# A change to a kernel

A Trainium2 kernel in raw Bass. Each change is traced through the code before it is run; then its result is given, and at the end why.

## The inputs

The reference program's inputs, by name, type and shape:

~~~text
x: float32 [32, 64, 256]
ctx_2048: float32 [32, 64, 256]
mask_BxS2_bk0: bool [32, 64]
g_xattn: float32 [2]
g_ffn: float32 [2]
L0_xattn_Wh: float32 [2, 128, 128]
L0_xattn_wg_w: float32 [256, 256]
L0_xattn_wo_w: float32 [256, 256]
L0_xattn_gn_gamma: float32 [256]
L0_xattn_gn_beta: float32 [256]
L0_ffn_gate_w: float32 [32, 256]
L0_ffn_bias_corr: float32 [32]
L0_ffn_up_w: float32 [32, 128, 256]
L0_ffn_down_w: float32 [32, 256, 128]
L0_ffn_shared_up_w: float32 [512, 256]
L0_ffn_shared_down_w: float32 [256, 512]
L1_ffn_w_gate: float32 [1024, 256]
L1_ffn_w_up: float32 [1024, 256]
L1_ffn_w_down: float32 [256, 1024]
L1_ffn_ln_weight: float32 [1024]
~~~

## The kernel

This version passes the check below. Parts that the changes do not touch are left out, as marked.

~~~python
from contextlib import ExitStack
import concourse.bass as bass
import numpy as np
from concourse import mybir
F32 = mybir.dt.float32
F16 = mybir.dt.float16
BF16 = mybir.dt.bfloat16
U32 = mybir.dt.uint32
I32 = mybir.dt.int32
U8 = mybir.dt.uint8
ALU = mybir.AluOpType
ACT = mybir.ActivationFunctionType
AX = mybir.AxisListType
P = 128
B, S, D = 32, 64, 256
T = B * S
NT = T // P
NP = NT // 2
K = D // P
H, HD = 2, 128
E, G, TOPG, TOPK, CAP = 32, 8, 4, 4, 128
HS = 512
NHS = HS // P
I = 1024
NI = I // P
# ... lines 26 to 31 stand in the diff
RA, RA_MASK = 25, 22
RA_STARTS = (0, 1, 2, 6, 7, 9, 11, 12, 13, 14, 15, 17, 19, 20, 21, 23, 24)
RB = 17
RB_STARTS = (0, 2, 4, 6)
class Item:
    def __init__(self, c, j=None):
        self.c, self.j, self.slot = c, j, c % 2
    def at(self, per=1, plus=0):
        if self.j is None:
            return self.c * per + plus
        assert self.c * per + plus >= 0
        return self.j * (2 * per) + (self.c * per + plus)
    def below(self, n):
        return self.j is None and self.c < n
def run_steps(eng, n, stages):
    top = max(lag for lag, _ in stages)
    first = top + 2
    turns = 0
    def step(t):
        for lag, stage in stages:
# ... lines 52 to 62 left out
def slot_free(done, i, per=1):
    return [] if i.below(2) else [(done, i.at(per, -per))]
def free(done, i, per=1, plus=0):
    return [] if i.below(1) else [(done, i.at(per, plus))]
# ... lines 67 to 70 left out
def build(nc, a, out):
    with ExitStack() as ctx:
        def sb(name, shape, dt=F32):
            return ctx.enter_context(nc.sbuf_tensor(name, shape, dt))
        def sem(name):
            return ctx.enter_context(nc.semaphore(name))
        psum = ctx.enter_context(nc.psum_tensor("psum", [P, 8, 512], F32))
        xn_dram = nc.dram_tensor("xn_dram", (T, D), F32, kind="Internal").ap()
        ye_dram = nc.dram_tensor("ye_dram", (E * CAP, D), F32, kind="Internal").ap()
        ident = sb("ident", [P, P])
# ... lines 81 to 87 left out
        sel = sb("sel", [2, P], BF16)
        mhalf = sb("mhalf", [P, 4])
        mround = sb("mround", [P, 1])
# ... lines 91 to 109 left out
        wdown = sb("wdown", [P, 1])
# ... lines 111 to 114 left out
        ctx_all = sb("ctx_all", [P, NT, D])
        ctxT_all = sb("ctxT_all", [P, K, T])
# ... lines 117 to 119 left out
        gath = big[:, 0, :].rearrange("p (s r d) -> p s r d", s=2, r=8)
        wraw = big[:, :, :].rearrange("p a n -> p (a n)")[:, 2 * NT * D - 3 * K * I:].rearrange("p (w n) -> p w n", w=3)
        bn = sb("bn", [P, 2, 2, 6])
        mv = sb("mv", [P, 2, 2, 2])
        ve = sb("ve", [P, 2, 2])
        rs = sb("rs", [P, 2, 2])
        sh = sb("sh", [P, 2, 2])
        bnx = sb("bnx", [P, 2, 2, 6])
        mvx = sb("mvx", [P, 2, 2, 2])
        vex = sb("vex", [P, 2, 2])
        rsx = sb("rsx", [P, 2, 2])
        shx = sb("shx", [P, 2, 2])
        xn = sb("xn", [P, 2, 2, D])
        xnT = sb("xnT", [P, 2, K, 2 * P])
        zr = sb("zr", [P, 2, 2, D])
        tr = sb("tr", [P, 2, K, 2 * P])
# ... lines 136 to 168 left out
        wk_all = sb("wk_all", [P, NT, TOPK])
        dst_all = sb("dst_all", [P, NT, TOPK], I32)
# ... lines 171 to 173 left out
        h2T = tr
        yr = rh[:, :, 0:2 * D].rearrange("p s (t d) -> p s t d", t=2)
# ... lines 176 to 178 left out
        psumr = sb("psumr", [P, 2, 2])
        prec = sb("prec", [P, 2, 2])
# ... lines 181 to 207 stand in the diff
        c_ctx = sem("ctx_in")
        c_w2 = sem("phase2_weights_in")
        c_w3 = sem("expert_weights_in")
        c_w4 = sem("ffn_weights_in")
# ... lines 212 to 219 stand in the diff
        gram_ps, gram_sb = sem("gram_ps"), sem("gram_sb")
        st1, rs1, xh1 = sem("stats1"), sem("rstd1"), sem("normed1")
# ... lines 222 to 225 left out
        am, at, bd = sem("a_matrix"), sem("a_transposed"), sem("a_blocks")
# ... lines 227 to 235 left out
        t3 = [sem(f"xe_transposed{e}") for e in range(2)]
        xeT3, u3, hr3 = sem("xeT_copied"), sem("h_ready"), sem("h_relu")
# ... lines 238 to 250 stand in the diff
        wait_values = {e.engine: [e.alloc_register(f"wait_value{n}") for n in range(4)]
                       for e in (nc.scalar, nc.vector, nc.gpsimd)}
        def hold(eng, *waits):
            waits = [(s, v) for s, v in waits if not isinstance(v, int) or v > 0]
            if eng.engine in wait_values and any(not isinstance(v, int) for _, v in waits):
                regs = iter(wait_values[eng.engine])
                values = []
                for _, v in waits:
                    if not isinstance(v, int):
                        reg = next(regs)
                        eng.reg_mov(reg, v)
                        v = reg
                    values.append(v)
                eng.wait_ge(half_ok, 1)
                waits = [(s, v) for (s, _), v in zip(waits, values)]
            for s, v in waits:
                eng.wait_ge(s, v)
# ... lines 268 to 271 left out
        def xt(i, t):
            return x_all[:, bass.ds(i.at(2, t), 1), :].rearrange("p a d -> p (a d)")
        def bank(b, *shape):
            v = psum[:, b, :]
            if len(shape) == 2:
                return v.rearrange("p (a b) -> p a b", a=shape[0])
            return v
        block = ctx.enter_context(nc.Block())
        @block.sync
        def _(sp):
            for name, t in (("whT", whT), ("wh", wh)):
                sp.dma_start(t[:, :, :], a[name]).then_inc(c_in, 16)
            sp.dma_start(ident[:, :], a["c_ident"]).then_inc(c_in, 16)
            sp.dma_start(dn[:, :, :], a["c_dn"]).then_inc(c_in, 16)
# ... lines 286 to 288 left out
            for i in range(2):
                sp.dma_start(x_all[:, tiles(Item(i)), :], xv[:, tiles(Item(i)), :]).then_inc(c_x[i], 16)
            with sp.Fori(0, (NP - 2) // 2) as j:
                for k in range(2):
                    i = Item(2 + k, j)
                    hold(sp, (c_x[k], i.at(8, -8 * k)))
                    sp.dma_start(x_all[:, tiles(i), :], xv[:, tiles(i), :]).then_inc(c_x[k], 16)
            sp.wait_ge(v1, NP // 2)
            for name, t in (("wg", wg), ("wo", wo), ("gateT", gateT), ("shup", shup), ("shdn", shdn), ("gnp", gnp)):
                sp.dma_start(t[:, :, :], a[name]).then_inc(c_w2, 16)
            for name, t in (("c_tri", tri), ("c_iota_c", iota_c), ("c_iota_e", iota_e), ("c_tokid", tokid)):
                sp.dma_start(t[:, :], a[name]).then_inc(c_w2, 16)
            sp.dma_start(biasc[:, :], a["bias"].to_broadcast([P, E])).then_inc(c_w2, 16)
            sp.wait_ge(v1, NP)
            sp.dma_start(upT[:, :, :, :], a["upT"]).then_inc(c_w3, 16)
            sp.dma_start(dnT[:, :, :], a["dnT"]).then_inc(c_w3, 16)
            sp.dma_start(ctx_all[:, :, :], cv).then_inc(c_ctx, 16)
            sp.dma_start(ctxT_all[:, :, :], ctv).then_inc(c_ctx, 16)
            xnv = xn_dram.rearrange("(n p) d -> p n d", p=P)
            def store_xn(i, s):
                hold(sp, (xn2, i.at(2, 2)))
                sp.dma_start(xnv[:, tiles(i), :], xn[:, s, :, :]).then_inc(xnst[s], 16)
            run_steps(sp, NP - 1, [(0, store_xn)])
            sp.wait_ge(o2, NP)
            sp.wait_ge(w2, NP)
            for n, name in enumerate(("w_gate", "w_up", "w_down")):
                sp.dma_start(wraw[:, n, :], a[name]).then_inc(c_w4, 16)
            store_xn(Item(NP - 1), (NP - 1) % 2)
            yev = ye_dram.rearrange("(e c) d -> c e d", c=CAP)
            def store_ye(i, s):
                hold(sp, (yc3, i.at(1, 1)))
                sp.dma_start(yev[:, tiles(i), :], yr[:, s, :, :]).then_inc(yst[s], 16)
            run_steps(sp, NG, [(0, store_ye)])
            sp.wait_ge(yc3, NG)
# ... lines 323 to 329 stand in the diff
                sp.wait_ge(ost[s], 16 * NP // 2)
        @block.gpsimd
        def _(pl):
            pl.memset(mhalf[:, :], -0.5).then_inc(half_ok, 1)
            pl.dma_start(gates[:, :], a["gates"].to_broadcast([P, 4])).then_inc(gates_in, 16)
            pl.dma_start(msk[:, :, :], a["mask"]).then_inc(mask_in, 16)
            pl.memset(ones[:, :], 1.0)
# ... lines 337 to 342 stand in the diff
            pl.memset(sel[:, :], 1.0).then_inc(half_ok, 1)
            pl.wait_ge(half_ok, 2)
            pl.affine_select(out=sel[:, :], in_=sel[:, :], compare_op=ALU.is_ge, fill=0.0, base=0,
                             pattern=[[1, P]], channel_multiplier=-S).then_inc(half_ok, 1)
            pl.wait_ge(half_ok, 3)
            pl.affine_select(out=sel[:, :], in_=sel[:, :], compare_op=ALU.is_ge, fill=0.0, base=S - 1,
                             pattern=[[-1, P]], channel_multiplier=S).then_inc(half_ok, 1)
            def rstd_shift(stats, val, mvb, veb, rsb, sh, eps, done):
                def stage(i, s):
                    hold(pl, (stats, val(i)))
                    pl.tensor_scalar(veb[:, s, :], mvb[:, s, :, 1], eps, None, ALU.add).then_inc(done, 1)
                    pl.tensor_scalar(sh[:, s, :], mvb[:, s, :, 0], -1.0, None, ALU.mult).then_inc(done, 1)
                    hold(pl, (done, i.at(4, 1)))
                    pl.tensor_tensor(rsb[:, s, :], veb[:, s, :], mhalf[:, 0:2], ALU.pow).then_inc(done, 1)
                    hold(pl, (done, i.at(4, 3)))
                    pl.tensor_tensor(sh[:, s, :], sh[:, s, :], rsb[:, s, :], ALU.mult).then_inc(done, 1)
                return stage
            def rstd(stats, val, mvb, veb, rsb, eps, done):
                def stage(i, s):
                    hold(pl, (stats, val(i)))
                    pl.tensor_scalar(veb[:, s, :], mvb[:, s, :, 1], eps, None, ALU.add).then_inc(done, 1)
                    hold(pl, (done, i.at(2, 1)))
                    pl.tensor_tensor(rsb[:, s, :], veb[:, s, :], mhalf[:, 0:2], ALU.pow).then_inc(done, 1)
                return stage
            run_steps(pl, NP, [(0, rstd(st1, lambda i: i.at(4, 4), mv, ve, rs, LN_EPS, rs1))])
            def route_weights(i, s):
                hold(pl, (ra, i.at(RA, RA)), *free(rb, i, RB))
                pl.tensor_scalar(wden[:, :, :], wden[:, :, :], 1e-20, None, ALU.add).then_inc(wns, 1)
                hold(pl, (wns, i.at(4, 1)))
                pl.tensor_tensor(wrec[:, :, 0], wden[:, :, 0], mone[:, :], ALU.pow).then_inc(wns, 1)
# ... lines 373 to 376 left out
                pl.tensor_scalar(wn[:, :, :], wn[:, :, :], tg[:, 2:3], ROUTE_SCALE, ALU.mult, ALU.mult).then_inc(wns, 1)
# ... lines 378 to 381 left out
            pl.wait_ge(su2, NP)
# ... lines 383 to 389 left out
            for s in range(2):
                pl.wait_ge(xnst[s], 16 * NP // 2)
            def gather_tokens(e):
                def stage(i, s):
                    hold(pl, (tixs[e], i.at(1, 1)), *slot_free(t3[e], i))
                    pl.indirect_dma_start(out=xe[:, s, e, :], out_offset=None, in_=xn_dram[:, :],
                                          in_offset=bass.IndirectOffsetOnAxis(ap=tix[:, s, e:e + 1], axis=0),
                                          bounds_check=T - 1, oob_is_err=False).then_inc(xg[2 * s + e], 16)
                return stage
            run_steps(pl, NG, [(1, gather_tokens(1)), (0, gather_tokens(0))])
# ... lines 400 to 429 stand in the diff
                return act.activation(dst_ap, src, func, **kw).then_inc(done, 1)
            ring = a["ctxT"].rearrange("(k p) t -> p k t", p=P)
            def load_ring(i, s):
                hold(act, *slot_free(s1, i))
# ... lines 434 to 451 left out
            def normalise(rsem, src, s, rsb, sh, done, dest, i, *waits):
                hold(act, (rsem, i.at(4, 4)), *waits)
                for t in range(2):
                    act.activation(dest[:, s, t, :], src(t), ACT.Identity, scale=rsb[:, s, t:t + 1],
                                   bias=sh[:, s, t:t + 1]).then_inc(done, 1)
# ... lines 457 to 461 left out
            def affine(i, s):
                hold(act, (zt2, i.at(1, 1)), *slot_free(wy2, i))
                for k in range(K):
                    ins = act.activation(tr[:, s, k, :], bank(2, K, 2 * P)[:, k, :], ACT.Identity,
                                         scale=gnp[:, 0, k:k + 1], bias=gnp[:, 1, k:k + 1])
# ... lines 467 to 482 left out
            def token_index(e):
                def stage(i, s):
                    hold(act, *slot_free(t3[e], i))
                    act.activation(tix[:, s, e:e + 1], idxf[:, bass.ds(i.at(2, e), 1)], ACT.Copy).then_inc(tixs[e], 1)
                return stage
            def copy_xeT(i, s):
                hold(act, (t3[0], i.at(1, 1)), (t3[1], i.at(1, 1)), *slot_free(u3, i))
                copy_to(xeT[:, s, :, :], bank(2, K, 2 * P), xeT3)
            def square_h(i, s):
                hold(act, (ht3, i.at(1, 1)), *slot_free(yd3, i))
                copy_to(h2T[:, s, 0, :], bank(4)[:, 0:2 * P], h23, ACT.Square)
            act.wait_ge(c_w4, 48)
            for n in range(3):
                act.activation(q_w[:, n, :], wraw[:, n, :], ACT.Abs, accum_out=wabs[:, n:n + 1]).then_inc(wq_a, 1)
# ... lines 497 to 545 stand in the diff
                return pe.matmul(o, l, r, start=first, stop=last, skip_group_check=True)
            pe.wait_ge(half_ok, 4)
            pe.wait_ge(c_in, 16 * 4)
            for h in range(H):
                ins = mm_(bank(0)[:, h * HD:(h + 1) * HD], whT[:, h, :], whT[:, h, :])
# ... lines 551 to 613 left out
            def p2_xt(i, s):
                last = i.j is None and i.c == NP - 1
# ... lines 616 to 635 left out
            def p2_sd(i, s):
                last = i.j is None and i.c == NP - 1
# ... lines 638 to 644 left out
            def p2_pos(i, s):
# ... lines 646 to 651 left out
                mm_(pos[:, E:2 * E], ones[:, :], mcum[:, :], False, True).then_inc(pos2, 1)
# ... lines 653 to 660 left out
            pe.wait_ge(vc1, NP)
# ... lines 662 to 665 left out
                def stage(i, s):
                    hold(pe, (xg[2 * s + e], landed(i, s)), *free(xeT3, i))
                    for k in range(K):
                        ins = pe.transpose(bank(2, K, 2 * P)[:, k, e * P:(e + 1) * P],
                                           xe[:, s, e, k * P:(k + 1) * P], ident[:, :])
                    ins.then_inc(t3[e], 1)
# ... lines 672 to 685 left out
            def p3_d(i, s):
                hold(pe, (h23, i.at(1, 1)), *slot_free(yc3, i))
                for e in range(2):
                    w = dnT[:, bass.ds(i.at(2, e), 1), :]
                    ins = mm_(bank(s, 2, D)[:, e, :], h2T[:, s, 0, e * P:(e + 1) * P],
                              w.rearrange("p a d -> p (a d)"))
                ins.then_inc(yd3, 1)
            pe.wait_ge(wq_a, 3)
            mm_(bank(6)[:, 0:3], onesf[:, :], wabs[:, 0:3]).then_inc(wq_s, 1)
# ... lines 695 to 773 stand in the diff
                def __init__(self, s_, i, per, n=0):
                    self.s, self.i, self.per, self.n = s_, i, per, n
                def __call__(self, ins):
                    self.n += 1
                    return ins.then_inc(self.s, 1)
                def sync(self, but=0):
                    hold(dve, (self.s, self.i.at(self.per, self.n - but)))
                def end(self):
                    assert self.n == self.per, (self.n, self.per)
            def stats(c, src, s, bnb, mvb):
                for t in range(2):
                    c(dve.bn_stats(bnb[:, s, t, :], src(t)))
                for t in range(2):
                    c.sync(1 - t)
                    c(dve.bn_aggr(mvb[:, s, t, :], bnb[:, s, t, :]))
# ... lines 789 to 795 left out
            def normalise(rsem, src, s, i, mvb, rsb, done, dest, *waits):
                hold(dve, (rsem, i.at(2, 2)), *waits)
                for t in range(2):
                    dve.tensor_scalar(dest[:, s, t, :], src(t), mvb[:, s, t, 0:1], rsb[:, s, t:t + 1],
                                      ALU.subtract, ALU.mult).then_inc(done, 1)
            def xtile(i):
                return lambda t: xt(i, t)
# ... lines 803 to 808 left out
            dve.wait_ge(s1, NP)
            dve.tensor_tensor(amat[:, :, 0:S], bank(3)[0:S, 0:H * S].rearrange("p (h t) -> p h t", h=H),
                              dn[:, :, :], ALU.mult).then_inc(am, 1)
            dve.wait_ge(am, 1)
            dve.scalar_tensor_tensor(amat[:, :, S:2 * S], amat[:, :, 0:S], -1.0, amat[:, :, 0:S],
                                     ALU.mult, ALU.max).then_inc(am, 1)
# ... lines 815 to 829 left out
            def wy(i, s):
                hold(dve, (aff, i.at(1, 1)), (w2, i.at(1, 1)), *slot_free(y2, i))
                dve.scalar_tensor_tensor(wyT[:, s, :, :], bank(3, K, 2 * P), 0.0, tr[:, s, :, :],
                                         ALU.max, ALU.mult).then_inc(wy2, 1)
# ... lines 834 to 841 left out
            def shared(i, s):
                hold(dve, (sd2, i.at(1, 1)))
                dve.scalar_tensor_tensor(x_all[:, tiles(i), :], bank(4, 2, D), tg[:, 2:3], x_all[:, tiles(i), :],
                                         ALU.mult, ALU.add).then_inc(sa2, 1)
# ... lines 846 to 933 left out
            def add_slots(i, s):
                hold(dve, (ix2, i.at(1, 1)), *free(ia2, i))
                dve.tensor_tensor(idxf[:, :], bank(1)[:, 2 * E:3 * E], idxf[:, :], ALU.add).then_inc(ia2, 1)
# ... lines 937 to 944 left out
            def relu_h(i, s):
                hold(dve, (u3, i.at(1, 1)), *slot_free(ht3, i))
                dve.tensor_scalar(hr[:, s, 0, :], bank(3)[:, 0:2 * P], 0.0, None, ALU.max).then_inc(hr3, 1)
            def copy_y(i, s):
# ... lines 949 to 954 stand in the diff
            dve.reciprocal(winv[:, :], wmean[:, :]).then_inc(wq_r, 1)
            dve.tensor_scalar(wdown[:, :], wmean[:, 2:3], 1.0 / 127.0, tg[:, 3:4], ALU.mult, ALU.mult).then_inc(wq_r, 1)
            dve.wait_ge(wq_r, 3)
            def ternary(i, s):
                n = K * I // NG
                cols = bass.ds(i.at(n), n)
                v = wraw[:, :, cols]
                c = Chain(wqs, i, 3)
                c(dve.tensor_tensor(v, v, winv[:, :, None].to_broadcast([P, 3, n]), ALU.mult))
                c.sync()
                c(dve.tensor_scalar(v, v, ROUND, ROUND + 1.0, ALU.add, ALU.min))
                c.sync()
# ... lines 967 to 988 stand in the diff
                   .then_inc(mx4, 1)
                hold(dve, (mx4, i.at(2, 1)))
                dve.tensor_scalar(nmx[:, s, :], smx[:, s, :], -SM_SCALE, None, ALU.mult).then_inc(mx4, 1)
            def x3(i, s):
                hold(dve, (ex4, i.at(1, 1)))
                c = Chain(x34, i, 8)
                c(dve.reciprocal(prec[:, s, :], psumr[:, s, :]))
                c.sync()
                c(dve.scalar_tensor_tensor(prt[:, s, :], smx[:, s, :], NEG / 2, prec[:, s, :], ALU.is_gt, ALU.mult))
                c.sync()
                hold(dve, (ro4, i.at(1, 1)))
                for t in range(2):
                    c(dve.scalar_tensor_tensor(xt(i, t), bank(6, 2, D)[:, t, :], prt[:, s, t:t + 1], xt(i, t),
                                               ALU.mult, ALU.add))
# ... lines 1003 to 1019 stand in the diff
                c(dve.reciprocal(qs[:, s, :], qc[:, s, :]))
                c(dve.tensor_tensor(cgu[:, s, :, :], qc[:, s, None, :].to_broadcast([P, 2, 2]),
                                    wmean[:, 0:2, None].to_broadcast([P, 2, 2]), ALU.mult))
                c.end()
# ... lines 1024 to 1072 stand in the diff
    expo = idx[None, :] - idx[:, None]
    d = np.where(expo[None] <= 0, gam[:, None, None] ** np.minimum(expo, 0)[None], np.float32(0)).astype(np.float32)
    d = d / np.sqrt(d.sum(axis=-1))[:, None, :]
# ... lines 1076 to 1083 left out
    def blocks(w, rows=P):
# ... lines 1085 to 1123 left out
~~~

## The check

Each version is built for the chip and then run in the instruction-level simulator with its race detector on. The run must end, and the outputs must be finite and agree with the reference within bounds. A version can fail by a data race, a semaphore race, a deadlock, NaN or inf, wrong values, a read of memory that it has not written, or a refusal by the build. The simulator fills memory that was never written with NaN and refuses most reads of bytes that still belong to an earlier tile.

## Change 1, to the kernel above

~~~diff
--- before.py
+++ after.py
@@ -26,6 +26,7 @@
 NG = E // 2
 ROUTE_SCALE = 2.5
 GN_EPS, LN_EPS, RMS_EPS, Q_EPS = 1e-3, 1e-5, 1e-6, 1e-5
+ROUND16 = 1536.0
 ROUND = 1.5 * 2.0 ** 23
 NEG = -1.6e31
 SM_SCALE = 1.0 / 16.0
@@ -181,27 +182,29 @@
         prt = sb("prt", [P, 2, 2])
         pT = rh[:, 1, 0:4 * P].rearrange("p (s m) -> p s m", s=2)
         x3n = zr
+        ident16 = sb("ident16", [P, P], F16)
+        q_up, q_down = sb("q_up", [P, 1]), sb("q_down", [P, 1])
         amx = sb("amx", [P, 2, 2])
         qc = sb("qc", [P, 2, 2])
         qs = sb("qs", [P, 2, 2])
         cgu = sb("cgu", [P, 2, 2, 2])
-        xq = tr
+        xq = tr[:, 0, :, :].bitcast(F16).rearrange("p k (s t d) -> p (k s) t d", s=1, t=2)
         xqT = rh[:, 0, 4 * P:8 * P].bitcast(BF16).rearrange("p (s k t) -> p s k t", s=2, k=K)
         upf = upT[:, :, :, :].rearrange("p e k h -> p (e k h)")
-        sg = upf[:, 0:2048].rearrange("p (s i) -> p s i", s=2)
-        hh = upf[:, 2048:4096].rearrange("p (s i) -> p s i", s=2)
-        hw = upf[:, 4096:6144].rearrange("p (s i) -> p s i", s=2)
+        sg = upf[:, 0:2048].rearrange("p (t i) -> p t i", t=2)
+        hh = upf[:, 2048:6144].rearrange("p (s t i) -> p s t i", s=2, t=2)
         sqj = upf[:, 6144:7168]
         lnw = upf[:, 7168:8192]
         dnf = dnT[:, :, :].rearrange("p e d -> p (e d)")
-        hq = dnf[:, 2048:4096].rearrange("p (s i) -> p s i", s=2)
-        hqT = dnf[:, 0:1024].bitcast(BF16).rearrange("p (s i) -> p s i", s=2)
+        hw = dnf[:, 2048:6144].rearrange("p (s t i) -> p s t i", s=2, t=2)
+        hq = dnf[:, 6144:7168].bitcast(F16).rearrange("p (t i) -> p t i", t=2)
+        hqT = dnf[:, 0:1024].bitcast(BF16).rearrange("p (t i) -> p t i", t=2)
         mnegb = shup[0:2, :, :].rearrange("p k n -> p (k n)").bitcast(BF16).rearrange("p (n a m) -> p n a m", n=NT, a=2)
-        sst = sb("sst", [P, 2, 1])
-        msq = sb("msq", [P, 2, 1])
-        rq = sb("rq", [P, 2, 1])
-        ham = sb("ham", [P, 2, 1])
-        hs1 = sb("hs1", [P, 2, 4])
+        sst = sb("sst", [P, 2, 2])
+        msq = sb("msq", [P, 2, 2])
+        rq = sb("rq", [P, 2, 2])
+        ham = sb("ham", [P, 2, 2])
+        hs1 = sb("hs1", [P, 2, 5, 2])
         c_in = sem("consts_in")
         c_x = [sem(f"x_in{i}") for i in range(2)]
         c_cr = [sem(f"ctxT_ring_in{i}") for i in range(2)]
@@ -212,8 +215,7 @@
         c_lnw = sem("ln_weight_in")
         tixs = [sem(f"token_index{e}") for e in range(2)]
         wns, wqs = sem("route_weight_steps"), sem("ternary_steps")
-        hss = [sem(f"h_rstd_steps{t}") for t in range(2)]
-        hsd = [sem(f"h_scale_steps{t}") for t in range(2)]
+        hss, hsd, id16 = sem("h_rstd_steps"), sem("h_scale_steps"), sem("ident16_ready")
         xsc, tbl = sem("x_scale_steps"), sem("table_loads")
         half_ok = sem("half_ok")
         gates_in, tg_ok = sem("gates_in"), sem("tanh_of_gates")
@@ -238,13 +240,17 @@
         ht3, h23, yd3, yc3 = sem("h_transposed"), sem("h_squared"), sem("ye_ready"), sem("ye_copied")
         yst = [sem(f"ye_stored{i}") for i in range(2)]
         gin = [[sem(f"rows_gathered{i}_{r}") for r in range(2)] for i in range(2)]
-        c4, rs4, xn4 = sem("combined"), sem("x2_rstd"), sem("x2_normed")
+        c4 = [sem(f"combined{t}") for t in range(2)]
+        rs4, xn4 = sem("x2_rstd"), sem("x2_normed")
         t4, xT4, sc4, mx4, ex4 = sem("x2_transposed"), sem("x2T_copied"), sem("scores4"), sem("scores_max"), sem("exp_done")
         pt4, pc4, ro4, x34 = sem("p_transposed"), sem("pT_copied"), sem("read_out"), sem("x3_stats")
-        rs5, qa5, q5, t5, qT5 = sem("x3_rstd"), sem("x3_absmax"), sem("x3_quant"), sem("xq_transposed"), sem("xqT_copied")
-        ga, gu, sl, hd, ssd = sem("gate_ready"), sem("up_ready"), sem("silu_done"), sem("h_done"), sem("h_sumsq")
-        hwd, hqd = sem("hw_done"), sem("h_quant")
-        ht, hc, dwn, fo = sem("hq_transposed"), sem("hqT_copied"), sem("down_ready"), sem("x4_ready")
+        xn5, rs5, qa5, q5, t5, qT5 = sem("x3_normed"), sem("x3_rstd"), sem("x3_absmax"), sem("x3_quant"), sem("xq_transposed"), sem("xqT_copied")
+        ga, gu = [sem(f"gate_ready{t}") for t in range(2)], [sem(f"up_ready{t}") for t in range(2)]
+        sl, hd = [sem(f"silu_done{t}") for t in range(2)], [sem(f"h_done{t}") for t in range(2)]
+        ssd, hwd = [sem(f"h_sumsq{t}") for t in range(2)], [sem(f"hw_done{t}") for t in range(2)]
+        hqd, dwn = [sem(f"h_quant{t}") for t in range(2)], [sem(f"down_ready{t}") for t in range(2)]
+        ht, hc = sem("hq_transposed"), sem("hqT_copied")
+        fo = [sem(f"x4_ready{t}") for t in range(2)]
         wq_a, wq_s, wq_r, wq_g = sem("w_abs"), sem("w_total"), sem("w_scale"), sem("w_quant")
         mask_in, mk = sem("mask_in"), sem("mask_ready")
         ost = [sem(f"out_stored{i}") for i in range(2)]
@@ -323,7 +329,7 @@
             sp.dma_start(lnw, a["lnw"].to_broadcast([P, I])).then_inc(c_lnw, 16)
             ov = out.rearrange("(n p) d -> p n d", p=P)
             def store_out(i, s):
-                hold(sp, (fo, i.at(2, 2)))
+                hold(sp, (fo[0], i.c + 1), (fo[1], i.c + 1))
                 sp.dma_start(ov[:, tiles(i), :], x_all[:, tiles(i), :]).then_inc(ost[s], 16)
             run_steps(sp, NP, [(0, store_out)])
             for s in range(2):
@@ -337,6 +343,8 @@
             pl.memset(onesf[:, :], 1.0)
             pl.memset(mround[:, :], -ROUND)
             pl.memset(mone[:, :], -1.0)
+            pl.memset(q_up[:, :], ROUND16)
+            pl.memset(q_down[:, :], -ROUND16)
             pl.memset(mcum[:, :], 0.0)
             pl.memset(idxf[:, :], 0.0)
             pl.memset(bda[:, :, :], 0.0)
@@ -400,30 +408,28 @@
             pl.wait_ge(wqs, 3 * NG)
             for s in range(2):
                 pl.wait_ge(yst[s], 16 * NG // 2)
-            def rows(part):
-                def stage(i, s):
-                    if part == 0:
-                        hold(pl, *slot_free(c4, i, 12))
-                    for r in range(2 * part, 2 * part + 2):
+            def rows(t, part):
+                def stage(i, s):
+                    hold(pl, (c4[t], 6 * (i.c - 2) + 4))
+                    for k in range(2 * part, 2 * part + 2):
                         pl.indirect_dma_start(
-                            out=gath[:, s, r, :], out_offset=None, in_=ye_dram[:, :],
-                            in_offset=bass.IndirectOffsetOnAxis(
-                                ap=dst_all[:, 2 * i.c + r // TOPK, r % TOPK:r % TOPK + 1], axis=0),
-                            bounds_check=E * CAP - 1, oob_is_err=False).then_inc(gin[s][r // TOPK], 16)
-                return stage
-            def h_rstd(t):
-                def stage(i, s):
-                    hold(pl, (ssd, i.at(2, t + 1)), *free(hqd, i, 2, t - 1))
-                    pl.tensor_scalar(msq[:, t, :], sst[:, t, :], 1.0 / I, RMS_EPS, ALU.mult, ALU.add)\
-                      .then_inc(hss[t], 1)
-                    hold(pl, (hss[t], i.at(2, 1)))
-                    pl.tensor_tensor(rq[:, t, :], msq[:, t, :], mhalf[:, 0:1], ALU.pow).then_inc(hss[t], 1)
-                return stage
+                            out=gath[:, s, t * TOPK + k, :], out_offset=None, in_=ye_dram[:, :],
+                            in_offset=bass.IndirectOffsetOnAxis(ap=dst_all[:, 2 * i.c + t, k:k + 1], axis=0),
+                            bounds_check=E * CAP - 1, oob_is_err=False).then_inc(gin[s][t], 16)
+                return stage
+            def x2_rstd(i, s):
+                hold(pl, (c4[0], 6 * (i.c + 1)), (c4[1], 6 * (i.c + 1)))
+                rstd_shift(c4[1], lambda i: 6 * (i.c + 1), mv, ve, rs, sh, LN_EPS, rs4)(i, s)
+            def h_rstd(i, s):
+                n = i.c
+                hold(pl, (ssd[0], n + 1), (ssd[1], n + 1), (hsd, 5 * (n - 1)))
+                pl.tensor_scalar(msq[:, s, :], sst[:, s, :], 1.0 / I, RMS_EPS, ALU.mult, ALU.add).then_inc(hss, 1)
+                hold(pl, (hss, 2 * n + 1))
+                pl.tensor_tensor(rq[:, s, :], msq[:, s, :], mhalf[:, 0:2], ALU.pow).then_inc(hss, 1)
             pl.wait_ge(rb, RB * NP)
             run_steps(pl, NP, [
-                (0, rows(0)), (1, rstd_shift(c4, lambda i: i.at(12, 12), mv, ve, rs, sh, LN_EPS, rs4)),
-                (0, rows(1)), (0, rows(3)), (0, rows(2)), (3, h_rstd(1)), (2, h_rstd(0)),
-                (1, rstd(x34, lambda i: i.at(8, 8), mvx, vex, rsx, LN_EPS, rs5))])
+                (5, h_rstd), (3, rstd(x34, lambda i: i.at(8, 8), mvx, vex, rsx, LN_EPS, rs5)), (1, rows(1, 0)),
+                (1, rows(1, 1)), (0, rows(0, 0)), (0, rows(0, 1)), (1, x2_rstd)])
         @block.scalar
         def _(act):
             def copy_to(dst_ap, src, done, func=ACT.Copy, **kw):
@@ -497,49 +503,54 @@
             act.wait_ge(ia2, NP)
             run_steps(act, NG, [(0, token_index(0)), (4, square_h), (2, copy_xeT), (0, token_index(1))])
             def x2n(i, s):
-                normalise(rs4, lambda t: xt(i, t), s, rs, sh, xn4, xn, i, *slot_free(t4, i))
+                normalise(rs4, lambda t: xt(i, t), s, rs, sh, xn4, xn, i, (t4, i.c - 1))
             def copy_x2T(i, s):
-                hold(act, (t4, i.at(1, 1)), *slot_free(sc4, i))
+                hold(act, (t4, i.c + 1), (sc4, i.c - 1))
                 copy_to(xnT[:, s, :, :], bank(4, K, 2 * P), xT4)
             def exps(i, s):
-                hold(act, (mx4, i.at(2, 2)), *slot_free(pt4, i))
+                hold(act, (mx4, 2 * (i.c + 1)), (pt4, i.c - 1))
                 for t in range(2):
                     ins = act.activation(pexp[:, s, t, :], bank(5)[:, t * P:(t + 1) * P], ACT.Exp, scale=SM_SCALE,
                                          bias=nmx[:, s, t:t + 1], accum_out=psumr[:, s, t:t + 1])
                 ins.then_inc(ex4, 1)
             def copy_pT(i, s):
-                hold(act, (pt4, i.at(1, 1)), *slot_free(ro4, i))
+                hold(act, (pt4, i.c + 1), (ro4, i.c - 1))
                 copy_to(pT[:, s, :], bank(4)[:, 0:2 * P], pc4, ACT.Identity, scale=tg[:, 1:2])
             def copy_xqT(i, s):
-                hold(act, (t5, i.at(1, 1)), *slot_free(gu, i, 2))
-                copy_to(xqT[:, s, :, :], bank(4, K, 2 * P), qT5, ACT.Identity, bias=mround[:, :])
+                hold(act, (t5, i.c + 1), (gu[1], i.c - 1), (ga[1], i.c - 1))
+                copy_to(xqT[:, s, :, :], bank(4, K, 2 * P), qT5, ACT.Identity, bias=q_down[:, :])
             def silu(t):
                 def stage(i, s):
-                    hold(act, (ga, i.at(2, t + 1)), *free(hd, i, 2, t - 1))
+                    hold(act, (ga[t], i.c + 1), (hd[t], i.c))
                     act.activation(sg[:, t, :].rearrange("p (b n) -> p b n", b=2), psum[:, 0:2, :], ACT.Silu,
-                                   scale=cgu[:, s, 0, t:t + 1]).then_inc(sl, 1)
+                                   scale=cgu[:, s, 0, t:t + 1]).then_inc(sl[t], 1)
                 return stage
             def sumsq(t):
                 def stage(i, s):
-                    hold(act, (hd, i.at(2, t + 1)), *([] if i.below(1) and t == 0 else [(ssd, i.at(2, t))]),
-                         *free(hss[t], i, 2, -1))
-                    act.activation(sqj, hh[:, t, :], ACT.Square, accum_out=sst[:, t, :]).then_inc(ssd, 1)
-                return stage
-            def copy_hqT(t, b):
-                def stage(i, s):
-                    hold(act, (ht, i.at(4, 2 * t + b + 1)), *free(dwn, i, 2, t - 1))
-                    copy_to(hqT[:, t, b * 512:(b + 1) * 512], bank(7), hc, ACT.Identity, bias=mround[:, :])
+                    hold(act, (hd[t], i.c + 1), (ssd[1 - t], i.c + (0 if t == 0 else 1)), (hss, 2 * (i.c - 1)))
+                    act.activation(sqj, hh[:, s, t, :], ACT.Square, accum_out=sst[:, s, t:t + 1]).then_inc(ssd[t], 1)
+                return stage
+            def hquant(t):
+                def stage(i, s):
+                    hold(act, (hsd, 5 * (i.c + 1)), (hwd[t], 2 * (i.c + 1)), (ht, 4 * i.c - 2 + 2 * t))
+                    copy_to(hq[:, t, :], hw[:, s, t, :], hqd[t], ACT.Identity, scale=hs1[:, s, 3, t:t + 1],
+                            bias=q_up[:, :])
+                return stage
+            def copy_hqT(c):
+                t, b = divmod(c, 2)
+                def stage(i, s):
+                    hold(act, (ht, 4 * i.c + c + 1), (dwn[t], i.c))
+                    copy_to(hqT[:, t, b * 512:(b + 1) * 512], bank(7), hc, ACT.Identity, bias=q_down[:, :])
                 return stage
             def load_table(func, n):
                 def stage(i, s):
-                    if not (i.below(1) and n == 0):
-                        hold(act, (tbl, i.at(2, n)))
+                    hold(act, (tbl, 2 * i.c + n))
                     act.activation(table[:, :], mround[:, :], func).then_inc(tbl, 1)
                 return stage
             run_steps(act, NP, [
-                (3, copy_hqT(1, 0)), (3, copy_hqT(1, 1)), (1, copy_xqT), (0, x2n), (2, copy_hqT(0, 0)),
-                (0, copy_x2T), (1, silu(0)), (1, load_table(ACT.Exp, 0)), (0, exps), (2, sumsq(1)),
-                (2, copy_hqT(0, 1)), (0, copy_pT), (1, sumsq(0)), (1, load_table(ACT.Silu, 1)), (1, silu(1))])
+                (5, copy_hqT(2)), (3, silu(1)), (1, copy_x2T), (5, copy_hqT(3)), (4, hquant(0)), (4, hquant(1)),
+                (1, load_table(ACT.Exp, 0)), (1, exps), (2, copy_xqT), (4, copy_hqT(0)), (3, sumsq(0)), (1, copy_pT),
+                (4, copy_hqT(1)), (1, load_table(ACT.Silu, 1)), (2, silu(0)), (3, sumsq(1)), (0, x2n)])
         @block.tensor
         def _(pe):
             def mm_(o, l, r, first=True, last=True):
@@ -695,79 +706,75 @@
             pe.wait_ge(c_w3, 32)
             run_steps(pe, NG, [(0, p3_t(0)), (2, p3_ht), (0, p3_t(1)), (1, p3_u), (2, p3_d)])
             def x2t(i, s):
-                hold(pe, (xn4, i.at(2, 2)), *free(qT5, i))
+                hold(pe, (xn4, 2 * (i.c + 1)), (pc4, i.c))
                 for t in range(2):
                     for k in range(K):
                         ins = pe.transpose(bank(4, K, 2 * P)[:, k, t * P:(t + 1) * P],
                                            xn[:, s, t, k * P:(k + 1) * P], ident[:, :])
                 ins.then_inc(t4, 1)
             def score(i, s):
-                hold(pe, (xT4, i.at(1, 1)), *free(ex4, i))
+                hold(pe, (xT4, i.c + 1), (ex4, i.c))
                 for t in range(2):
                     o = bank(5)[:, t * P:(t + 1) * P]
-                    mm_(o, sel[:, :], mnegb[:, bass.ds(i.at(2, t), 1), :, :].rearrange("p n a m -> p (n a m)"),
+                    mm_(o, sel[:, :], mnegb[:, bass.ds(2 * i.c + t, 1), :, :].rearrange("p n a m -> p (n a m)"),
                         True, False)
                     for k in range(K):
                         ins = mm_(o, xnT[:, s, k, t * P:(t + 1) * P],
-                                  ctxT_all[:, k, bass.ds(i.at(2 * P, t * P), P)], False, k == K - 1)
+                                  ctxT_all[:, k, bass.ds(2 * i.c * P + t * P, P)], False, k == K - 1)
                 ins.then_inc(sc4, 1)
             def pt(i, s):
-                hold(pe, (ex4, i.at(1, 1)), (xT4, i.at(1, 1)))
+                hold(pe, (ex4, i.c + 1), (xT4, i.c + 1), (qT5, i.c))
                 for t in range(2):
                     ins = pe.transpose(bank(4)[:, t * P:(t + 1) * P], pexp[:, s, t, :], ident[:, :])
                 ins.then_inc(pt4, 1)
             def read(i, s):
-                hold(pe, (pc4, i.at(1, 1)), *free(x34, i, 8, -4))
+                hold(pe, (pc4, i.c + 1), (x34, 8 * i.c - 4))
                 for t in range(2):
                     ins = mm_(bank(6, 2, D)[:, t, :], pT[:, s, t * P:(t + 1) * P],
-                              ctx_all[:, bass.ds(i.at(2, t), 1), :].rearrange("p a d -> p (a d)"))
+                              ctx_all[:, bass.ds(2 * i.c + t, 1), :].rearrange("p a d -> p (a d)"))
                 ins.then_inc(ro4, 1)
             def xqt(i, s):
-                hold(pe, (q5, i.at(2, 2)), (pc4, i.at(1, 1)))
+                hold(pe, (q5, 2 * (i.c + 1)), (xT4, min(i.c + 2, NP)), (pc4, i.c + 1))
                 for t in range(2):
                     for k in range(K):
-                        ins = pe.transpose(bank(4, K, 2 * P)[:, k, t * P:(t + 1) * P],
-                                           xq[:, s, t, k * P:(k + 1) * P], ident[:, :])
+                        ins = mm_(bank(4, K, 2 * P)[:, k, t * P:(t + 1) * P],
+                                  xq[:, s, t, k * P:(k + 1) * P], ident16[:, :])
                 ins.then_inc(t5, 1)
-            def project(w, t):
-                def stage(i, s):
-                    if w == 0:
-                        hold(pe, (qT5, i.at(1, 1)), *([] if i.below(1) and t == 0 else [(sl, i.at(2, t))]),
-                             *(free(fo, i, 2, -1) if t else slot_free(fo, i, 2)))
-                    else:
-                        hold(pe, (qT5, i.at(1, 1)), *([] if i.below(1) and t == 0 else [(hd, i.at(2, t))]))
+            def project(w, t, *before):
+                def stage(i, s):
+                    hold(pe, (qT5, i.c + 1), *[(b[0], min(i.c + b[1], NP)) for b in before])
                     for b in range(2):
                         for k in range(K):
                             ins = mm_(psum[:, 2 * w + b, :], xqT[:, s, k, t * P:(t + 1) * P],
                                       q_w[:, w, k * I + b * 512:k * I + (b + 1) * 512], k == 0, k == K - 1)
-                    ins.then_inc(gu if w else ga, 1)
-                return stage
-            def hqt(t, b):
-                def stage(i, s):
-                    first = i.below(1) and t == 0 and b == 0
-                    hold(pe, (hqd, i.at(2, t + 1)), *([] if first else [(hc, i.at(4, 2 * t + b))]))
-                    for c in range(4):
-                        ins = pe.transpose(bank(7)[:, c * P:(c + 1) * P],
-                                           hq[:, t, (4 * b + c) * P:(4 * b + c + 1) * P], ident[:, :])
+                    ins.then_inc((gu if w else ga)[t], 1)
+                return stage
+            def hqt(c):
+                t, b = divmod(c, 2)
+                def stage(i, s):
+                    hold(pe, (hqd[t], i.c + 1), (hc, 4 * i.c + c))
+                    for n in range(4):
+                        ins = mm_(bank(7)[:, n * P:(n + 1) * P],
+                                  hq[:, t, (4 * b + n) * P:(4 * b + n + 1) * P], ident16[:, :])
                     ins.then_inc(ht, 1)
                 return stage
-            def down(t):
-                def stage(i, s):
-                    last = i.j is None and i.c == NP - 1
-                    hold(pe, (hc, i.at(4, 2 * t + 2)), (sl, i.at(2, 2 if last else 3 + t)),
-                         *free(fo, i, 2, t - 1))
+            def down(t, *before):
+                def stage(i, s):
+                    hold(pe, (hc, 4 * i.c + 2 * t + 2), (fo[t], i.c), *[(b[0], min(i.c + b[1], NP)) for b in before])
                     for c in range(NI):
                         ins = mm_(bank(t)[:, 0:D], hqT[:, t, c * P:(c + 1) * P],
                                   q_w[:, 2, c * D:(c + 1) * D], c == 0, c == NI - 1)
-                    ins.then_inc(dwn, 1)
+                    ins.then_inc(dwn[t], 1)
                 return stage
             pe.wait_ge(c_ctx, 32)
             pe.wait_ge(mk, 2)
             pe.wait_ge(wqs, 3 * NG)
+            pe.wait_ge(id16, 1)
             run_steps(pe, NP, [
-                (3, hqt(1, 1)), (3, down(1)), (1, xqt), (2, hqt(0, 0)), (1, project(0, 0)), (0, x2t),
-                (0, score), (1, project(1, 0)), (2, hqt(0, 1)), (1, project(1, 1)), (0, pt), (2, down(0)),
-                (0, read), (1, project(0, 1)), (2, hqt(1, 0))])
+                (4, hqt(1)), (2, project(0, 0, (sl[1], 0), (fo[0], -2), (fo[1], -2))), (1, read), (4, hqt(2)),
+                (2, project(1, 0, (hd[1], 0))), (2, project(0, 1, (sl[0], 1))), (0, x2t), (4, hqt(3)),
+                (4, down(0, (sl[1], 3))), (0, score), (4, down(1, (sl[1], 3))), (3, hqt(0)), (1, xqt),
+                (2, project(1, 1, (hd[0], 1))), (0, pt)])
         @block.vector
         def _(dve):
             class Chain:
@@ -949,6 +956,7 @@
                 st = landed_before(yst[s], i, s)
                 hold(dve, (yd3, i.at(1, 1)), *st)
                 dve.tensor_copy(yr[:, s, :, :], bank(s, 2, D)).then_inc(yc3, 1)
+            dve.tensor_copy(ident16[:, :], ident[:, :]).then_inc(id16, 1)
             dve.wait_ge(wq_s, 1)
             dve.tensor_scalar(wmean[:, :], bank(6)[:, 0:3], 1.0 / (I * D), Q_EPS, ALU.mult, ALU.max).then_inc(wq_r, 1)
             dve.wait_ge(wq_r, 1)
@@ -967,22 +975,22 @@
                 c(dve.tensor_scalar(q_w[:, :, cols], v, ROUND - 1.0, ROUND, ALU.max, ALU.subtract))
                 c.end()
             run_steps(dve, NG, [(1, ternary), (3, copy_y), (1, relu_h)])
-            def combine(i, s):
-                c = Chain(c4, i, 12)
-                if not i.below(1):
-                    hold(dve, *[(gin[s][t], i.at(8 * TOPK, 16 * TOPK - 8 * TOPK * s)) for t in range(2)])
-                order = [(k, t) for k in range(TOPK) for t in range(2)]
-                for k, t in sorted(order, key=lambda kt: kt[1]) if i.below(1) else order:
-                    if i.below(1) and k == 0:
-                        dve.wait_ge(gin[s][t], 16 * TOPK)
-                    if k > 0:
-                        c.sync(0 if i.below(1) else 1)
-                    w = wk_all[:, bass.ds(i.at(2, t), 1), k:k + 1].rearrange("p a b -> p (a b)")
-                    c(dve.scalar_tensor_tensor(xt(i, t), gath[:, s, t * TOPK + k, :], w, xt(i, t),
-                                               ALU.mult, ALU.add))
-                c.sync()
-                stats(c, xtile(i), s, bn, mv)
-                c.end()
+            def combine(t):
+                def stage(i, s):
+                    c = Chain(c4[t], i, 6)
+                    hold(dve, (gin[s][t], 16 * TOPK * (i.c // 2 + 1)))
+                    for k in range(TOPK):
+                        if k > 0:
+                            c.sync()
+                        w = wk_all[:, bass.ds(2 * i.c + t, 1), k:k + 1].rearrange("p a b -> p (a b)")
+                        c(dve.scalar_tensor_tensor(xt(i, t), gath[:, s, t * TOPK + k, :], w, xt(i, t),
+                                                   ALU.mult, ALU.add))
+                    c.sync()
+                    c(dve.bn_stats(bn[:, s, t, :], xt(i, t)))
+                    c.sync()
+                    c(dve.bn_aggr(mv[:, s, t, :], bn[:, s, t, :]))
+                    c.end()
+                return stage
             def smax(i, s):
                 hold(dve, (sc4, i.at(1, 1)), *slot_free(x34, i, 8))
                 dve.tensor_reduce(smx[:, s, :], bank(5)[:, 0:2 * P].rearrange("p (t m) -> p t m", t=2), AX.X, ALU.max)\
@@ -1003,17 +1011,17 @@
                 c.sync()
                 stats(c, xtile(i), s, bnx, mvx)
                 c.end()
+            def x3_norm(i, s):
+                hold(dve, (rs5, 2 * (i.c + 1)), (x34, 8 * (i.c + 1)))
+                for t in range(2):
+                    dve.tensor_scalar(x3n[:, s, t, :], xt(i, t), mvx[:, s, t, 0:1], rsx[:, s, t:t + 1],
+                                      ALU.subtract, ALU.mult).then_inc(xn5, 1)
             def x3_absmax(i, s):
-                hold(dve, (rs5, i.at(2, 2)), (x34, i.at(8, 8)))
-                c = Chain(qa5, i, 3)
-                for t in range(2):
-                    c(dve.tensor_scalar(x3n[:, s, t, :], xt(i, t), mvx[:, s, t, 0:1], rsx[:, s, t:t + 1],
-                                        ALU.subtract, ALU.mult))
-                c.sync()
-                c(dve.tensor_reduce(amx[:, s, :], x3n[:, s, :, :], AX.X, ALU.max, apply_absolute_value=True))
-                c.end()
+                hold(dve, (xn5, 2 * (i.c + 1)))
+                dve.tensor_reduce(amx[:, s, :], x3n[:, s, :, :], AX.X, ALU.max, apply_absolute_value=True)\
+                   .then_inc(qa5, 1)
             def x_scale(i, s):
-                hold(dve, (qa5, i.at(3, 3)))
+                hold(dve, (qa5, i.c + 1))
                 c = Chain(xsc, i, 3)
                 c(dve.tensor_scalar(qc[:, s, :], amx[:, s, :], Q_EPS, 1.0 / 127.0, ALU.max, ALU.mult))
                 c.sync()
@@ -1024,49 +1032,47 @@
             def x3_quant(i, s):
                 hold(dve, (xsc, i.at(3, 3)), *slot_free(t5, i))
                 for t in range(2):
-                    dve.tensor_scalar(xq[:, s, t, :], x3n[:, s, t, :], qs[:, s, t:t + 1], ROUND, ALU.mult, ALU.add)\
+                    dve.tensor_scalar(xq[:, s, t, :], x3n[:, s, t, :], qs[:, s, t:t + 1], ROUND16, ALU.mult, ALU.add)\
                        .then_inc(q5, 1)
             def h_(t):
                 def stage(i, s):
-                    hold(dve, (gu, i.at(2, t + 1)), (sl, i.at(2, t + 1)), *free(ssd, i, 2, t - 1))
-                    dve.scalar_tensor_tensor(hh[:, t, :].rearrange("p (b n) -> p b n", b=2), psum[:, 2:4, :],
+                    hold(dve, (gu[t], i.c + 1), (sl[t], i.c + 1), (ssd[t], i.c - 1))
+                    dve.scalar_tensor_tensor(hh[:, s, t, :].rearrange("p (b n) -> p b n", b=2), psum[:, 2:4, :],
                                              cgu[:, s, 1, t:t + 1], sg[:, t, :].rearrange("p (b n) -> p b n", b=2),
-                                             ALU.mult, ALU.mult).then_inc(hd, 1)
+                                             ALU.mult, ALU.mult).then_inc(hd[t], 1)
                 return stage
             def hw_(t):
                 def stage(i, s):
-                    hold(dve, (hd, i.at(2, t + 1)))
-                    dve.tensor_tensor(hw[:, t, :], hh[:, t, :], lnw[:, :], ALU.mult).then_inc(hwd, 1)
-                    hold(dve, (hwd, i.at(4, 2 * t + 1)))
-                    dve.tensor_reduce(ham[:, t, :], hw[:, t, :], AX.X, ALU.max, apply_absolute_value=True)\
-                       .then_inc(hwd, 1)
-                return stage
-            def hquant(t):
-                def stage(i, s):
-                    hold(dve, (hss[t], i.at(2, 2)), (hwd, i.at(4, 2 * t + 2)))
-                    c = Chain(hsd[t], i, 4)
-                    c(dve.tensor_scalar(hs1[:, t, 0:1], ham[:, t, :], rq[:, t, :], Q_EPS, ALU.mult, ALU.max))
-                    c.sync()
-                    c(dve.reciprocal(hs1[:, t, 1:2], hs1[:, t, 0:1]))
-                    c(dve.tensor_tensor(hs1[:, t, 3:4], hs1[:, t, 0:1], wdown[:, :], ALU.mult))
-                    c.sync(1)
-                    c(dve.tensor_scalar(hs1[:, t, 2:3], hs1[:, t, 1:2], rq[:, t, :], 127.0, ALU.mult, ALU.mult))
-                    c.sync()
-                    c.end()
-                    hold(dve, *free(ht, i, 4, 2 * t - 2))
-                    dve.tensor_scalar(hq[:, t, :], hw[:, t, :], hs1[:, t, 2:3], ROUND, ALU.mult, ALU.add)\
-                       .then_inc(hqd, 1)
-                return stage
+                    hold(dve, (hd[t], i.c + 1), (hqd[t], i.c - 1))
+                    dve.tensor_tensor(hw[:, s, t, :], hh[:, s, t, :], lnw[:, :], ALU.mult).then_inc(hwd[t], 1)
+                    hold(dve, (hwd[t], 2 * i.c + 1))
+                    dve.tensor_reduce(ham[:, s, t:t + 1], hw[:, s, t, :], AX.X, ALU.max, apply_absolute_value=True)\
+                       .then_inc(hwd[t], 1)
+                return stage
+            def hscale(i, s):
+                hold(dve, (hss, 2 * (i.c + 1)), (hwd[0], 2 * (i.c + 1)), (hwd[1], 2 * (i.c + 1)),
+                     (hqd[0], i.c - 1), (hqd[1], i.c - 1))
+                c = Chain(hsd, i, 5)
+                c(dve.tensor_tensor(hs1[:, s, 0, :], ham[:, s, :], rq[:, s, :], ALU.mult))
+                c.sync()
+                c(dve.tensor_scalar(hs1[:, s, 1, :], hs1[:, s, 0, :], Q_EPS, None, ALU.max))
+                c(dve.tensor_scalar(hs1[:, s, 4, :], hs1[:, s, 0, :], Q_EPS, wdown[:, :], ALU.max, ALU.mult))
+                c.sync(1)
+                c(dve.reciprocal(hs1[:, s, 2, :], hs1[:, s, 1, :]))
+                c.sync()
+                c(dve.scalar_tensor_tensor(hs1[:, s, 3, :], hs1[:, s, 2, :], 127.0, rq[:, s, :], ALU.mult, ALU.mult))
+                c.end()
             def final(t):
                 def stage(i, s):
-                    hold(dve, (dwn, i.at(2, t + 1)))
-                    dve.scalar_tensor_tensor(xt(i, t), bank(t)[:, 0:D], hs1[:, t, 3:4], xt(i, t),
-                                             ALU.mult, ALU.add).then_inc(fo, 1)
+                    hold(dve, (dwn[t], i.c + 1), (hsd, 5 * (i.c + 1)))
+                    dve.scalar_tensor_tensor(xt(i, t), bank(t)[:, 0:D], hs1[:, s, 4, t:t + 1], xt(i, t),
+                                             ALU.mult, ALU.add).then_inc(fo[t], 1)
                 return stage
             dve.wait_ge(c_lnw, 16)
             run_steps(dve, NP, [
-                (1, x3), (2, hquant(0)), (1, x3_absmax), (3, final(1)), (1, x_scale), (0, combine), (1, x3_quant),
-                (2, h_(1)), (2, hw_(1)), (0, smax), (1, h_(0)), (1, hw_(0)), (2, final(0)), (2, hquant(1))])
+                (4, hw_(1)), (2, x3), (3, h_(0)), (4, hscale), (0, combine(0)), (2, x3_norm), (2, x3_absmax),
+                (2, x_scale), (1, smax), (2, x3_quant), (3, hw_(0)), (5, final(0)), (5, final(1)), (3, h_(1)),
+                (0, combine(1))])
 def decay_masks():
     gam = (1.0 - 2.0 ** (-5.0 - np.arange(H, dtype=np.float32))).astype(np.float32)
     idx = np.arange(S, dtype=np.float32)
~~~

### Trace

1. Hunks in order.
- Constants: `ROUND16 = 1536.0`.
- Buffers: `ident16`, `q_up` and `q_down` are new. `xq` becomes F16 in `tr[:,0]`. `hh` and `hw` get a slot dimension, `hq` is F16, and `sst/msq/rq/ham/hs1` grow.
- Semaphores: `c4, ga, gu, sl, hd, ssd, hwd, hqd, dwn, fo` become pairs. `hss/hsd` become single; `xn5` and `id16` are new.
- SP: `store_out` waits on both `fo`.
- Pool: two memsets; `rows(t, part)`, `x2_rstd`, `h_rstd`, top lag 5.
- ACT: waits written with `i.c`, new `hquant`, `q_down` bias, new order.
- PE: identity matmuls replace two transposes; new order, banks 0-7.
- DVE: the `ident16` copy, split `combine`, `x3_norm`, `hscale`, new order.

2. Is `i.c` an absolute index? In a Fori turn it would be only the constant part of `i.at`. The printed line is `turns = 0`, and the body of `run_steps` is left out. The old `rows` already addressed `dst_all[:, 2 * i.c + ...]`. With zero turns every Item has `j` None, so `i.c` runs 0..7 (NP = 8) and `hold` drops values ≤ 0.

3. Aliases. `hh` is upf 2048..6144 = 2·2·1024 floats, between `sg` (0..2048) and `sqj` (6144). `hw` is dnf 2048..6144; `hq` is 1024 floats, or 2048 halves, at 6144..7168; `hqT` is 0..1024. No two overlap. `tr[:,0]` is [P,2,256] fp32, in halves [P,2,512], split as 2 slots × 2 × 256. Phase 3 read `upT`, `dnT` and `tr` on PE. The new writes follow `copy_y`, directly on DVE or through waits, and `copy_y` waited on `yd3`.

4. Numbers. At 1536 the fp16 spacing is 1, so `x*qs+1536` stored as F16 is an integer, and 1536±127 stays inside [1024,2048). `mm_(o, xq, ident16)` computes `lhsT.T @ rhs`, so it transposes; both operands are F16 and the PSUM output is fp32. Bias `q_down` leaves |q| ≤ 127, exact in bf16. `hs1[3]` is 127·rq/max(ham·rq, eps), and `hs1[4]` is max(…)·wdown: the old formulas.

5. First writers. `ident16` is written by DVE with `id16`, and PE has `pe.wait_ge(id16, 1)`. `ident` reached DVE through PE's `c_in` wait and later PE increments. `q_up` and `q_down` are Pool memsets with no semaphore; could ACT read too early? `copy_xqT` needs `t5`, hence `q5`, hence `rs5`, a later Pool instruction over all partitions. Each Q7 core works through its own share in turn, so the memset share precedes it. `hquant` follows `hss` likewise.

6. Gathers. `rows` waits `c4[t] >= 6(c-2)+4`: c=0 and 1 none, c=2 gives 4, c=7 gives 34. That is the four multiply-adds of item c-2 on the same slot. `combine` waits 64·(c//2+1) on `gin[s][t]`: 64 for c=0, 256 for c=7. Item c+2 cannot add to that semaphore before the wait has passed, so partial counts cannot mix. The chain has 4+1+1 = 6 increments.

7. Bank 4. PE runs `x2t(t)`, then `xqt(t-1)`, then `pt(t)`. `x2t` needs `pc4 >= t`, which is `copy_pT(t-1)`. `xqt(t-1)` needs `xT4 >= t+1`, which is `copy_x2T(t)`. `pt(t)` needs `qT5 >= t`. At t=0 no `xqt` exists and `pt` waits `xT4 >= 1`; at t=8 the clamp to NP leaves `pc4 >= 8` guarding `xqt(7)`. Every reuse has a wait.

8. Banks 0 and 1 carry gate projections and down outputs. In PE step t: `project(0,0)` of t-2 waits `sl[1] >= t-2` and both `fo >= t-4`, so `final(t-5)` has read the last down. `project(0,1)` waits `sl[0] >= t-1`. `down(t-4)` waits `sl[1] >= t-1`, so `silu(1)` of t-2 has read. At t=11, `down(7)` clamps to 8, which is reached. Banks 2-3: `hd[1] >= n`, then `hd[0] >= n+1`. Bank 5: `ex4 >= n`. Bank 6: `x34 >= 8n-4`, the fourth step of `x3(n-1)`. Bank 7: `hc >= 4n+c` against `ht >= 4n+c+1`, strictly alternating.

9. Slot reuse. `hh`: `ssd[t] >= n-1` covers ACT; `hw_(n-2)` was completed on DVE by its `hwd` wait. `hw`: `hqd[t] >= n-1`. `hq`: `ht >= 4n-2+2t`, so for n=1 it is 2 and 4, both halves of that t. `hqT`: `dwn[t] >= n`. `sst`: `hss >= 2(n-1)`. `rq`: `hsd >= 5(n-1)`. `hs1[3]`: `hqd >= n-1`. `hs1[4]`: on DVE `final(n-2)` precedes `hw_(1)` of n, and `hscale(n)` waits `hwd[1] >= 2(n+1)`, which covers that read. `cgu`: `h_(1)` of n-2 runs before `x_scale(n)` and has waited `sl[1]`. `xqT`: `ga[1], gu[1] >= n-1`. `xq`: `t5` of n-2.

10. Does the new order deadlock? Steady turn: `combine(1)` of t, last in DVE turn t, needs `rows(1,*)` in Pool turn t+1. Ahead of that are `h_rstd(t-4)`, needing `sumsq` in ACT turn t-1, and `rstd` of `x3(t-2)`, second in DVE turn t. No return edge. `hscale(t-4)` needs that `h_rstd`, which follows Pool turn t's `x2_rstd(t-1)`, met by DVE turn t-1.

11. PE turn t-1 against ACT turn t: `hqt(2)` frees `copy_hqT(2)`; `project(0,1)` frees `silu(1)`; `x2t(t-1)` frees `copy_x2T`; `hqt(3)` frees `copy_hqT(3)`. `down(1)` waits on that copy, and `hqt(0)` on `hquant(0)`, fed by `hscale(t-4)`. `score(t-1)` feeds `smax`, ahead of `x3_quant(t-2)` on DVE and `exps` on ACT; `xqt(t-2)` follows. `project(1,1)` of t-3 needs `h_(0)`, early in DVE turn t. `pt(t-1)` frees `copy_pT`.
In PE turn t, `hqt(1)` frees `copy_hqT(1)`. `project(0,0)` of t-2 needs `copy_xqT(t-2)`, earlier in ACT turn t, and `final(t-5)`. It frees `silu(0)`, then `sumsq(1)` needs `h_(1)` of t-3, whose inputs are done. `x2n(t)` needs `x2_rstd(t)`, which needs only `combine(t)`. All edges point backward. Tail turns drop stages, and their targets stay within NP.

12. Does a changed count miss its target? `hsd` has five increments (`sync(1)` after three waits for two, covering row 1), `hss` two, `hwd` two, `ht` and `hc` four, `qa5` one, `xn5` two. All match their waits. `store_out` needs `fo[t] >= c+1`, after the final write.

13. Operands and room. No Pool operand is in PSUM, and `h_` takes one PSUM input. The new scalar columns are fp32 [P,1]. Growth is about 350 bytes per partition and ten semaphores; the total cannot be formed.

14. The riskiest new access is `down` writing banks 0-1 between projections; `(sl[1], 3)` with `(fo[0], -2), (fo[1], -2)` closes it. The main residue is the unseen body of `run_steps`. No fault follows from the printed lines, so the forecast is that the check passes.

Verdict before the run: it passes the check (chance of passing: 83 in 100).

### Result

The version passed the check.

## Why change 1 passed

A near version failed with a data race:

~~~text
PsumBankConflict: PSUM bank conflict (core 0): PE WRITE(psum) and the earlier DVE READ(psum) both use PSUM bank 0, partitions 0-31, and nothing orders them: the earlier instruction is DVE instruction #921 and engine PE is only synchronized with DVE instructions through #920.
[cut]
~~~

From that version to this one:

~~~diff
--- before.py
+++ after.py
@@ -761,5 +761,5 @@
             def down(t, *before):
                 def stage(i, s):
-                    hold(pe, (hc, 4 * i.c + 2 * t + 2), *[(b[0], min(i.c + b[1], NP)) for b in before])
+                    hold(pe, (hc, 4 * i.c + 2 * t + 2), (fo[t], i.c), *[(b[0], min(i.c + b[1], NP)) for b in before])
                     for c in range(NI):
                         ins = mm_(bank(t)[:, 0:D], hqT[:, t, c * P:(c + 1) * P],
~~~

The weak place is PSUM banks 0 and 1 as the pipeline drains. `down(t)` writes `bank(t)`; `final(t)` of the previous item reads it on DVE.

While projections run, `project(0, 0, (sl[1], 0), (fo[0], -2), (fo[1], -2))`, earlier in the PE turn, waits for that read: in turn 9 item 7 waits for both `fo` at 5, covering `final` of item 4 before `down` of item 5.

No `project(0, 0)` exists in turns 10 and 11. `down` of items 6 and 7 still waits on `hc`, fed by `hquant` after `hscale`. On DVE, `hscale` of item n comes before `final` of item n-1, so that chain alone does not prove the read done; the `sl[1]` wait, clamped to 8, does not prove it for items 6 and 7 either. With the stages in their listed order, item 6 is still ordered by a longer route: `hqt(3)`, ahead of `down(0)` on PE, waits for `copy_hqT(2)` of item 6, which follows `sumsq(1)` of item 7 on ACT, and that waits for `h_(1)` of item 7, which follows `final` of item 5 on DVE. For item 7 there is no later `h_(1)`, so nothing orders `final` of item 6 before `down`. `(fo[t], i.c)` closes it, with `fo[t]` at 7.

The near version lacks only that term. Its message shows a PE write to bank 0 unordered with DVE #921, PE knowing DVE only through #920. It does not name the items. In turn 11 `hscale` of item 7 is directly followed on DVE by `final(0)` of item 6, so #920 and #921 fit `down(0)` of item 7 against that read.

The rule comes from the message, and the Trainium skill agrees: accesses by two engines to one PSUM bank and quadrant must be ordered.

On a chip. No chip run of this version is shown, and a pass in the simulator leaves that open.

The trace in hindsight. The forecast was right, but the closing reason is wrong. Step 8 decided it and is false in the drain: "both `fo >= t-4`, so `final(t-5)` has read the last down". In turns 10 and 11 `project(0,0)` would need items 8 and 9, which do not exist, so it supplies no wait. For turn 11 the step checked only the `sl[1]` clamp. Turn 10 is covered by the longer route above; turn 11 is not.

Step 14 is false in "`(sl[1], 3)` with `(fo[0], -2), (fo[1], -2)` closes it". The near version kept those waits and raced; `(fo[t], i.c)` closes it.

Steps 2, 10 and 11 lean on the left-out body of `run_steps`. The pass settles, for the simulator, the doubts over turn order, space and the `q_up`/`q_down` memsets.

To carry over. When a software-pipelined stage reuses a PSUM bank under a wait held by another stage, check the drain turns where that other stage no longer runs, and find the reusing stage's own wait on the last reader.
